# A change to a kernel

A Trainium2 kernel in raw Bass. Each change is traced through the code before it is run; then its result is given, and at the end why.

## The inputs

From the reference program:

~~~python
kernel_name = 'mk_conv_seq_d2_conv_nhwc512_r4_cb8d41'
~~~

The reference program's inputs, by name, type and shape:

~~~text
x: float32 [4, 16, 16, 128]
L0_conv_ln_g: float32 [128]
L0_conv_ln_b: float32 [128]
L0_conv_wq: float32 [128, 128]
L0_conv_bq: float32 [128]
L0_conv_wv: float32 [128, 128]
L0_conv_bv: float32 [128]
L0_conv_dw_w: float32 [128, 1, 7, 7]
L0_conv_dw_b: float32 [128]
L0_conv_pw_w: float32 [2, 128, 1, 1]
L0_conv_mq_w: float32 [128, 128]
L0_conv_mq_b: float32 [128]
L0_conv_mk_w: float32 [128, 128]
L0_conv_mk_b: float32 [128]
L0_conv_mv_w: float32 [128, 128]
L0_conv_mv_b: float32 [128]
L0_conv_mo_w: float32 [128, 128]
L0_conv_mo_b: float32 [128]
L0_conv_mlp_w: float32 [128, 128]
L0_conv_mlp_b: float32 [128]
L1_conv_w1: float32 [2, 8, 16, 16]
L1_conv_b1: float32 [2, 8, 16]
L1_conv_w2: float32 [2, 8, 16, 16]
L1_conv_b2: float32 [2, 8, 16]
~~~

## The kernel

This version passes the check below. Parts that the changes do not touch are left out, as marked.

~~~python
from contextlib import ExitStack
import numpy as np
import concourse.bass as bass
from concourse import mybir
ALU = mybir.AluOpType
ACT = mybir.ActivationFunctionType
F32 = mybir.dt.float32
F32R = mybir.dt.float32r
AX_X = mybir.AxisListType.X
B, H, W, C = 4, 16, 16, 128
P = 128
HEADS, HD = 8, 16
KS, PAD, R = 7, 3, 2
HG = H // R
KEYS = HG * HG
TILES = B * 2
EPS = 1e-5
SPARSITY = 0.01
COORD = 4.0 * 0.5 * (W - 1)
def tile_tokens(par):
    return [(2 * h2 + par, 2 * w2 + half) for half in range(2) for h2 in range(8) for w2 in range(8)]
def frequency_pairs(par):
    first, fixed, second, seen = [], [], [], set()
    for h in range(par, H, 2):
        for v in range(W):
# ... lines 26 to 29 left out
            if a == b:
                fixed.append(a)
            else:
                first.append(a)
                second.append(b)
    return first, fixed, second
PAIRS = [len(frequency_pairs(par)[0]) for par in range(2)]
FIXED = [len(frequency_pairs(par)[1]) for par in range(2)]
SUMS = max(n + f for n, f in zip(PAIRS, FIXED))
CONST_W = {"ident": P, "wsd": 4 * SUMS, "winv": 2 * P, "cas": P, "center": P, "dist": 2 * KEYS, "lower": 1,
           "vmask": P, "rowsum": 32, "block": 8, "half": 8}
CONST = {}
# ... lines 42 to 45 left out
CONST_N = _at
VECTORS = ["ln_g", "ln_b", "dw_b", "bq", "bv", "mq_b", "mk_b", "mv_b", "b2n", "mo_b", "b1k", "b1n",
           "b1s", "b2k", "pw0", "pw1"]
VEC = {n: i for i, n in enumerate(VECTORS)}
PH, CG = R * R, P // (R * R)
SHIFTS = [(a, b) for a in (0, -1, 1, -2) for b in (0, -1, 1, -2)]
CHUNK = 4
VEC0 = P + CG + 2 * PH
EARLY_N = VEC0 + len(VECTORS)
TAPS_N = len(SHIFTS) * PH + CG
WEIGHTS = ["wqT", "mq", "wvT", "mk", "mv", "moT", "mlp"]
LATE = {n: (i * P, (i + 1) * P) for i, n in enumerate(WEIGHTS)}
# ... lines 58 to 62 left out
LATE_N = _at + P
ROWS = ["ln_g", "ln_b", "mlp_b"]
# ... lines 65 to 68 left out
    def cas(n):
        t = np.arange(n)
        a = 2.0 * np.pi * (np.outer(t, t) % n) / n
        return np.cos(a) + np.sin(a)
    cw = cas(W)
    wsd, winv = np.zeros((P, 2, 2 * SUMS)), np.zeros((P, 2, P))
    for par in range(2):
# ... lines 76 to 96 left out
    which = np.arange(P) // KEYS
# ... lines 98 to 102 left out
def picks():
    return np.kron(np.eye(HEADS), np.ones(KEYS)).astype(np.float32)
def reach(shift):
    first = max(0, -shift)
    return first, HG - abs(shift), first + shift
MIX_ORDER = [(0, 0, 0), (0, 0, 1), (1, 0, 0), (4, 1, 0), (4, 1, 1), (1, 0, 1), (0, 1, 0), (0, 1, 1),
             (2, 0, 0), (2, 0, 1), (1, 1, 0), (1, 1, 1), (3, 0, 0), (3, 0, 1), (2, 1, 0), (2, 1, 1),
             (3, 1, 0), (3, 1, 1)]
def build(nc, x_tok, x_chan, early, taps, late, rows, const, pick, out):
    with ExitStack() as ctx:
        def sb(name, shape, dt=F32):
            return ctx.enter_context(nc.sbuf_tensor(name, shape, dt))
        def sem(name):
            return ctx.enter_context(nc.semaphore(name))
# ... lines 117 to 150 left out
        it = sb("it", [C, B, 2, KEYS])
# ... lines 152 to 184 left out
        rd = sb("rd", [C, 2, 2, 2, SUMS])
        pm = sb("pm", [C, 2, 2, 2, 3 * SUMS])
        o1 = sb("o1", [P, 2, 2, 2, 2, P])
        yc = sb("yc", [C, 2, 2, 2, P])
        ys = sb("ys", [C, 2, 2, 2, P])
# ... lines 190 to 192 left out
        bank = [ctx.enter_context(nc.psum_tensor(f"bank{i}", [P, 512], F32)) for i in range(8)]
# ... lines 194 to 202 left out
        def const_ap(name):
            return cs[:, CONST[name][0]:CONST[name][1]]
        def late_ap(name):
            return lw[:, LATE[name][0]:LATE[name][1]]
        def vec(name):
            i = VEC0 + VEC[name]
            return ew[:, i:i + 1]
# ... lines 210 to 218 left out
        wkn = fl[:, 2, :].rearrange("p (h n) -> p h n", h=2)
        low_half, high_half = slice(0, 64), slice(64, P)
        d_x, d_early, d_taps, d_rows, d_const, d_late, d_xc, d_pick, d_out = (
            sem("d_" + n) for n in ("x0", "early", "taps", "rows", "const", "late", "xc", "pick", "out"))
# ... lines 223 to 243 left out
        s_out, s_stats2, s_mv2, s_var2, s_rstd2, s_um, s_u, s_u2, s_ug, s_x1 = (
            sem("s_" + n) for n in ("out", "stats2", "mv2", "var2", "rstd2", "um", "u", "u2", "ug", "x1"))
        s_ctps, s_ct, s_tps, s_rd, s_pm, s_o1, s_o1d, s_yps, s_yc, s_ys, s_ydps, s_yd, s_fps, s_fin = (
            [sem(f"s_{n}{par}") for par in range(2)]
            for n in ("ctps", "ct", "tps", "rd", "pm", "o1", "o1d", "yps", "yc", "ys", "ydps", "yd", "fps", "fin"))
        def tap_chunk(engine, c):
            n = CHUNK * PH
            return engine.tensor_tensor(
                diag[:, CHUNK * c:CHUNK * c + CHUNK].rearrange("p m j n -> p (m j) n"),
                tw[:, n * c:n * c + n].unsqueeze(2).broadcast_to([P, n, CG]),
                tw[:, TAPS_N - CG:TAPS_N].unsqueeze(1).broadcast_to([P, n, CG]), ALU.mult)
        def halves(g, par):
            n = 2 * (PAIRS[par] + FIXED[par])
            o = mix_bank[g][par][:, 512 - 2 * n:512].rearrange("p (a b n) -> p a b n", a=2, b=2)
            return o[:, 0], o[:, 1]
        block = ctx.enter_context(nc.Block())
        @block.sync
        def _(sp):
            for b in range(B):
                sp.dma_start(xt[:, 2 * b:2 * b + 2, :], x_tok[:, 2 * b:2 * b + 2, :]).then_inc(d_x[b], 16)
            sp.dma_start(lw[:, 0:LATE_N], late).then_inc(d_late, 16)
            sp.dma_start(cs[:], const).then_inc(d_const, 16)
            sp.dma_start(pk[:], pick).then_inc(d_pick, 16)
            sp.dma_start(xc[:], x_chan).then_inc(d_xc, 16)
            for g in range(2):
                for par in range(2):
                    sp.wait_ge(s_fin[par], g + 1)
                    sp.dma_start(out[:, 4 * g + par:4 * g + par + 3:2, :],
                                 fin[:, 4 * g + par:4 * g + par + 3:2, :]).then_inc(d_out, 16)
            sp.wait_ge(d_out, 64)
        @block.gpsimd
        def _(pool):
            pool.memset(ones[:], 1.0).then_inc(s_ones, 1)
            pool.memset(spare0[:], 0.0).then_inc(s_spare, 1)
            pool.memset(mhalf[:], -0.5).then_inc(s_mhalf, 1)
            pool.wait_ge(s_mhalf, 1)
            for b in range(B):
                pool.wait_ge(s_var, b + 1)
                pool.tensor_tensor(rstd[:, 2 * b:2 * b + 2], vareps[:, 2 * b:2 * b + 2], mhalf[:, 0:2],
                                   ALU.pow).then_inc(s_rstd, 1)
            pool.wait_ge(d_taps, 16)
            pool.wait_ge(s_xn, 4)
            for c in range(2):
                tap_chunk(pool, c).then_inc(s_diag, 1)
            pool.wait_ge(s_rb, 1)
            pool.wait_ge(s_xn, 2)
            pool.wait_ge(s_xn1, 2)
            pool.tensor_tensor(xg[:, 0:4, :], xn[:, 0:4, :], rb[:, 0:1, :].broadcast_to([P, 4, C]),
                               ALU.mult).then_inc(s_xg, 1)
            pool.wait_ge(s_xg, 1)
            pool.tensor_tensor(xl[:, 0:4, :], xg[:, 0:4, :], rb[:, 1:2, :].broadcast_to([P, 4, C]),
                               ALU.add).then_inc(s_xl, 1)
            pool.wait_ge(d_late, 16)
            w2pair = lw[:, LATE["w2"][0]:LATE["w2T"][1]].rearrange("p (i s n) -> p i s n", i=2, s=2)
            abpair = ab[:].rearrange("p (i s) n -> p i s n", i=2)
            pool.tensor_tensor(abpair[:, :, 0], w2pair[:, :, 0], w2pair[:, :, 1], ALU.add).then_inc(s_ab, 1)
            pool.tensor_tensor(abpair[:, :, 1], w2pair[:, :, 0], w2pair[:, :, 1], ALU.subtract).then_inc(s_ab, 1)
            pool.wait_ge(d_const, 16)
            w1pair = lw[:, LATE["w1"][0]:LATE["w1"][1]].rearrange("p (i n) -> p i n", i=2)
            pool.tensor_tensor(bd1[:], w1pair.unsqueeze(2).broadcast_to([C, 2, 8, 16]),
                               block8.unsqueeze(1).unsqueeze(3).broadcast_to([C, 2, 8, 16]), ALU.mult).then_inc(s_bd1, 1)
            pool.wait_ge(s_ab, 2)
            pool.tensor_tensor(abd[:], ab[:].unsqueeze(2).broadcast_to([C, 4, 8, 16]),
                               half8.unsqueeze(1).unsqueeze(3).broadcast_to([C, 4, 8, 16]), ALU.mult).then_inc(s_abd, 1)
            pool.wait_ge(s_abd, 1)
            pool.tensor_tensor(m1[:], ident, abd[:, 1].rearrange("p a n -> p (a n)"), ALU.add).then_inc(s_m1, 1)
            def low(dst, whole, high, done):
                pool.tensor_tensor(dst, whole, high.bitcast(F32), ALU.subtract).then_inc(done, 1)
            pool.wait_ge(s_wt, 2)
            pool.wait_ge(s_qh, 2)
            low(qlo[:, 0:2], qh[:, 0:2], qhr[:, 0:2], s_qlo)
            def keys(b):
                pool.tensor_tensor(kbd[:, b], ksb[:, b:b + 1, :].broadcast_to([C, HEADS, KEYS]),
                                   block8.unsqueeze(2).broadcast_to([C, HEADS, KEYS]), ALU.mult).then_inc(s_kbd, 1)
            def keys_low(b):
                pool.wait_ge(s_kbr, b)
                pool.wait_ge(s_kbd, b)
                low(klo[:, b], kbd[:, b], kbr[:, b], s_klo)
            pool.wait_ge(s_ksb, 1)
            keys(1)
            keys(2)
            keys_low(1)
            keys(3)
            keys_low(2)
            pool.wait_ge(s_qh2, 2)
            low(qlo[:, 2:4], qh[:, 2:4], qhr[:, 2:4], s_qlo)
            keys_low(3)
            pool.wait_ge(d_xc, 16)
            pool.wait_ge(s_ob, 1)
            tiles = [slice(4 * g, 4 * g + 4) for g in range(2)]
            for t in tiles:
                pool.tensor_tensor(xc[:, t, :], xc[:, t, :], ob[:].unsqueeze(1).broadcast_to([C, 4, P]),
                                   ALU.add).then_inc(s_xc, 1)
            pool.wait_ge(s_iw, 2)
            low(iw[:, 2 * C:3 * C], wmlp, iw[:, C:2 * C], s_iwl)
            for g, t in enumerate(tiles):
                pool.wait_ge(s_xch, g + 1)
                low(xcl[:, t, :], xc[:, t, :], xch[:, t, :], s_xcl)
            for b in range(B):
                pool.wait_ge(s_var2, b + 1)
                pool.tensor_tensor(rstd2[:, 2 * b:2 * b + 2], vareps2[:, 2 * b:2 * b + 2],
                                   mhalf[:, 0:2], ALU.pow).then_inc(s_rstd2, 1)
                if b < 2:
                    pool.wait_ge(s_rows, 1)
                    pool.wait_ge(s_um, 2 * b + 2)
                    pool.tensor_tensor(u[:, 2 * b:2 * b + 2, :], um[:, 2 * b:2 * b + 2, :],
                                       mlp_row[:].unsqueeze(1).broadcast_to([P, 2, C]), ALU.add).then_inc(s_u, 1)
            b1s = vec("b1s")
            for g in range(2):
                for par in range(2):
                    n = PAIRS[par] + FIXED[par]
                    pool.wait_ge(s_pm[par], 2 * g + 2)
                    pool.tensor_scalar(o1[high_half, 0, g, par], pm[low_half, g, par, :, n:n + P], b1s[low_half, 0:1],
                                       0.0, ALU.add, ALU.max).then_inc(s_o1d[par], 1)
                    pool.tensor_scalar(o1[low_half, 1, g, par], pm[high_half, g, par, :, 0:P], b1s[high_half, 0:1],
                                       0.0, ALU.add, ALU.max).then_inc(s_o1d[par], 1)
        @block.scalar
        def _(act):
            act.dma_start(ew[:], early).then_inc(d_early, 16)
            act.dma_start(rr[:], rows).then_inc(d_rows, 16)
            act.dma_start(tw[:], taps).then_inc(d_taps, 16)
            act.wait_ge(s_spare, 1)
            act.activation(spare[:, 0:1], spare0[:, 0:1], ACT.Gelu)
            def normalise(b):
                act.wait_ge(s_nmr, b + 1)
                act.activation(xn[:, 2 * b + 1, :], xt[:, 2 * b + 1, :], ACT.Identity, bias=nmr[:, b:b + 1],
                               scale=rstd[:, 2 * b + 1:2 * b + 2]).then_inc(s_xn1, 1)
            act.wait_ge(d_early, 16)
            for k in range(2):
                act.copy(pwb[:, k, :], vec(f"pw{k}").broadcast_to([C, P])).then_inc(s_pwb, 1)
            normalise(0)
            normalise(1)
            act.wait_ge(s_rbps, 1)
            act.copy(rb[:], ps_t[1][:, 0:3 * C].rearrange("p (a n) -> p a n", n=C)).then_inc(s_rb, 1)
            normalise(2)
            normalise(3)
            act.wait_ge(d_late, 16)
            act.activation(gmlp[:], late_ap("mlp"), ACT.Copy, scale=vec("ln_g")).then_inc(s_gmlp, 1)
            act.wait_ge(d_const, 16)
            act.copy(iw[:, 0:C], ident).then_inc(s_iw, 1)
            act.wait_ge(d_pick, 16)
            act.mul(negpick[:], pk[:], -1.0).then_inc(s_negid, 1)
            act.wait_ge(s_fwps, 1)
            act.copy(fw[:], ps_mix[0][:].rearrange("p (a n) -> p a n", a=4)).then_inc(s_fw, 1)
            act.copy(iw[:, C:2 * C], ps_mix[0][:, 3 * P:4 * P]).then_inc(s_iw, 1)
            act.wait_ge(s_convps, 1)
            act.activation(og[:], ps_t[1][:, 0:256].rearrange("c (b n) -> c b n", b=B), ACT.Gelu,
                           bias=vec("dw_b")).then_inc(s_og, 1)
            act.wait_ge(s_gps, 1)
            act.copy(lw[:, LATE_N:LATE_N + P], ps_s[1][:, 0:P]).then_inc(s_g, 1)
            for n, k in enumerate((1, 0)):
                act.wait_ge(s_off, n + 1)
                act.activation(th[:, k], ps_t[k][:, 0:256].rearrange("p (b n) -> p b n", b=B),
                               ACT.Tanh).then_inc(s_th, 1)
            for i in range(3):
                act.wait_ge(s_dist, min(i, 1) + 1)
                act.activation(absd[:, i], dist[:, min(i, 1)], ACT.Abs,
                               bias=const_ap("lower") if i == 2 else 0.0).then_inc(s_abs, 1)
            def queries(dst, g, done):
                act.wait_ge(s_fb, 1)
                act.wait_ge(s_qhps, g + 1)
                act.activation(dst[:, 2 * g:2 * g + 2], (ps_av, ps_out)[g][:].rearrange("p (b a n) -> p b a n", b=2, a=2),
                               ACT.Identity, bias=fb[:, 0:1]).then_inc(done, 1)
            queries(qhr, 0, s_qh)
            queries(qh, 0, s_qh)
            act.wait_ge(s_itps, 1)
            act.copy(it[:, 1:B], ps_mix[0][:, KEYS:B * KEYS].rearrange("p (b n) -> p b n", b=B - 1)
                     .unsqueeze(2).broadcast_to([C, B - 1, 2, KEYS])).then_inc(s_it, 1)
            act.wait_ge(s_kps, 2)
            act.activation(ksb[:], ps_t[1][:, 0:256].rearrange("p (b n) -> p b n", b=B), ACT.Identity,
                           bias=fb[:, 1:2]).then_inc(s_ksb, 1)
            act.activation(spare[:, 1:2], spare0[:, 0:1], ACT.Exp)
            def keys(b):
                act.wait_ge(s_kbd, b)
                act.copy(kbr[:, b], kbd[:, b]).then_inc(s_kbr, 1)
            def exp(b):
                if b >= 2:
                    act.wait_ge(s_av, b - 1)
                for a in range(2):
                    act.wait_ge(s_st, 2 * b + a + 1)
                    act.activation(pt[:, b % 2, 2 * a:2 * a + 2, :],
                                   ps_t[a][:].rearrange("p (i n) -> p i n", i=2), ACT.Exp).then_inc(s_exp, 1)
            def mlp_scaled(b):
                act.wait_ge(s_rstd2, b + 1)
                for i in range(2):
                    act.activation(um[:, 2 * b + i, :], out_bank[b][:, 256 * i + C:256 * i + 2 * C], ACT.Copy,
                                   scale=rstd2[:, 2 * b + i:2 * b + i + 1]).then_inc(s_um, 1)
            def gelu(b):
                act.wait_ge(*((s_u, b + 1) if b < 2 else (s_u2, 2 * b - 2)))
                t = slice(2 * b, 2 * b + 2)
                act.activation(ug[:, t, :], u[:, t, :], ACT.Gelu).then_inc(s_ug, 1)
            def sums(g, par):
                act.wait_ge(s_ctps[par], 2 * g + 2)
                n = 2 * (PAIRS[par] + FIXED[par])
                act.copy(ct[:, g, par, :, 0:n], mix_bank[g][par][:, 0:2 * n].rearrange("p (b n) -> p b n", b=2)
                         ).then_inc(s_ct[par], 1)
            def turned_max(b):
                if b >= 2:
                    act.wait_ge(s_st, 2 * b - 2)
                act.wait_ge(s_mxtps, b + 1)
                act.copy(mxt[:, b % 2], turn_bank[b][0:HEADS, 0:2 * P]).then_inc(s_mxt, 1)
            def differences(g, par):
                act.wait_ge(s_tps[par], g + 1)
                n = PAIRS[par] + FIXED[par]
                act.copy(rd[:, g, par, :, 0:n], halves(g, par)[1]).then_inc(s_rd[par], 1)
            def relus(g, par):
                act.wait_ge(s_pm[par], 2 * g + 2)
                n = PAIRS[par] + FIXED[par]
                act.activation(o1[low_half, 0, g, par], pm[low_half, g, par, :, 0:P], ACT.Relu,
                               bias=vec("b1k")[low_half]).then_inc(s_o1[par], 1)
                act.activation(o1[high_half, 1, g, par], pm[high_half, g, par, :, n:n + P], ACT.Relu,
                               bias=vec("b1n")[high_half]).then_inc(s_o1[par], 1)
            def back(g, par):
                act.wait_ge(s_ydps[par], g + 1)
                act.copy(yd[:, g, par], mix_bank[g][par][:, 256:512].rearrange("p (b n) -> p b n", b=2)
                         ).then_inc(s_yd[par], 1)
            def products():
                act.wait_ge(s_flps, 1)
                act.copy(fl[:], ps_mix[0][:, 0:3 * P].rearrange("p (a n) -> p a n", a=3)).then_inc(s_fl, 1)
            def residual_high(g):
                act.wait_ge(s_xc, g + 1)
                act.copy(xch[:, 4 * g:4 * g + 4, :], xc[:, 4 * g:4 * g + 4, :]).then_inc(s_xch, 1)
            keys(1)
            turned_max(0)
            queries(qhr, 1, s_qh2)
            products()
            exp(0)
            keys(2)
            queries(qh, 1, s_qh2)
            keys(3)
            turned_max(1)
            exp(1)
            turned_max(2)
            residual_high(0)
            residual_high(1)
            exp(2)
            turned_max(3)
            exp(3)
            mlp_scaled(0)
            gelu(0)
            mlp_scaled(1)
            gelu(1)
            sums(0, 0)
            sums(0, 1)
            gelu(2)
            differences(0, 0)
            gelu(3)
            differences(0, 1)
            relus(0, 0)
            sums(1, 0)
            sums(1, 1)
            relus(0, 1)
            differences(1, 0)
            differences(1, 1)
            relus(1, 0)
            relus(1, 1)
            back(0, 0)
            back(0, 1)
            back(1, 0)
            back(1, 1)
        @block.vector
        def _(dve):
            def statistics(b):
                dve.wait_ge(d_x[b], 16)
                for i in (2 * b, 2 * b + 1):
                    dve.bn_stats(stats[:, i, :], xt[:, i, :]).then_inc(s_stats, 1)
                for i in (2 * b, 2 * b + 1):
                    dve.wait_ge(s_stats, i + 1)
                    dve.bn_aggr(mv[:, i, :], stats[:, i, :]).then_inc(s_mv, 1)
                dve.wait_ge(s_mv, 2 * b + 2)
                dve.tensor_scalar(vareps[:, 2 * b:2 * b + 2], mv[:, 2 * b:2 * b + 2, 1], EPS, None,
                                  ALU.add).then_inc(s_var, 1)
            def normalise(b):
                i = 2 * b
                dve.wait_ge(s_rstd, b + 1)
                dve.tensor_scalar(nmr[:, b:b + 1], mv[:, i + 1, 0:1], rstd[:, i + 1:i + 2], -1.0,
                                  ALU.mult, ALU.mult).then_inc(s_nmr, 1)
                dve.tensor_scalar(xn[:, i, :], xt[:, i, :], mv[:, i, 0:1], rstd[:, i:i + 1],
                                  ALU.subtract, ALU.mult).then_inc(s_xn, 1)
            statistics(0)
            statistics(1)
            normalise(0)
            statistics(2)
            normalise(1)
            statistics(3)
            normalise(2)
            dve.wait_ge(s_colsum, 1)
            dve.wait_ge(d_early, 16)
            for j in range(PH):
                dve.scalar_tensor_tensor(out=qbias[:, j], in0=ps_t[0][:, 0:CG], scalar=ew[:, P + CG + j:P + CG + j + 1],
                                         in1=ew[:, P:P + CG], op0=ALU.mult, op1=ALU.add).then_inc(s_qbias, 1)
            normalise(3)
            dve.wait_ge(s_qbias, PH)
            for g in range(2):
                dve.wait_ge(s_qps, g + 1)
                for j in range(PH):
                    i = P + CG + PH + j
                    dve.scalar_tensor_tensor(
                        out=qp[:, j, 2 * g:2 * g + 2].rearrange("p b h w -> p (b h w)").rearrange("p (t n) -> p t n", n=CG),
                        in0=ps_s[g][:, P * j:P * j + P].rearrange("p (t n) -> p t n", n=CG), scalar=ew[:, i:i + 1],
                        in1=qbias[:, j:j + 1, :].broadcast_to([P, PH, CG]),
                        op0=ALU.mult, op1=ALU.add).then_inc(s_qimg, 1)
            dve.wait_ge(d_taps, 16)
            for c in range(2, 4):
                tap_chunk(dve, c).then_inc(s_diag2, 1)
            dve.wait_ge(s_fbps, 1)
            i = VEC0 + VEC["mq_b"]
            dve.tensor_tensor(fb[:, 0:3], ps_mix[1][:, 0:3], ew[:, i:i + 3], ALU.add).then_inc(s_fb, 1)
            dve.wait_ge(s_rb, 1)
            dve.wait_ge(s_xn1, 4)
            dve.wait_ge(s_xn, 4)
            dve.tensor_tensor(xg[:, 4:8, :], xn[:, 4:8, :], rb[:, 0:1, :].broadcast_to([P, 4, C]),
                              ALU.mult).then_inc(s_xg2, 1)
            dve.wait_ge(s_xg2, 1)
            dve.tensor_tensor(xl[:, 4:8, :], xg[:, 4:8, :], rb[:, 1:2, :].broadcast_to([P, 4, C]),
                              ALU.add).then_inc(s_xl2, 1)
            dve.wait_ge(s_gps, 1)
            dve.wait_ge(s_g, 1)
            dve.tensor_tensor(mlp_row[:], ps_s[1][:, P:2 * P], rb[:, 2, :], ALU.add).then_inc(s_rows, 1)
            for i, k in enumerate((1, 0)):
                dve.wait_ge(s_th, i + 1)
                dve.scalar_tensor_tensor(out=dist[:, i], in0=th[:, k], scalar=COORD,
                                         in1=dconst[:, i:i + 1, :].broadcast_to([P, B, KEYS]),
                                         op0=ALU.mult, op1=ALU.add).then_inc(s_dist, 1)
            for i in range(3):
                dve.wait_ge(s_abs, i + 1)
                dve.tensor_scalar(hat[:, i], absd[:, i], -1.0, 0.0, ALU.add, ALU.min).then_inc(s_hat, 1)
                if i >= 1:
                    dve.wait_ge(s_hat, i + 1)
                    dve.tensor_tensor(wt[:, i - 1], hat[:, 0], hat[:, i], ALU.mult).then_inc(s_wt, 1)
            dve.wait_ge(s_fb3ps, 1)
            dve.tensor_tensor(ob[:], ps_mix[1][:, 0:1], vec("mo_b"), ALU.add).then_inc(s_ob, 1)
            dve.tensor_tensor(fb[:, 3:4], ps_mix[1][:, 1:2], vec("b2n"), ALU.add).then_inc(s_fb3, 1)
            dve.wait_ge(s_it0ps, 1)
            dve.tensor_copy(it[:, 0], ps_s[0][:, 0:KEYS].unsqueeze(1).broadcast_to([C, 2, KEYS])).then_inc(s_it0, 1)
            def row_max(b):
                if b >= 2:
                    dve.wait_ge(s_mxtps, b - 1)
                for q in range(2):
                    dve.wait_ge(s_s, 2 * b + q + 1)
                    dve.tensor_reduce(mx[:, b % 2, q], ps_s[q][:].rearrange("p (i n) -> p i n", n=KEYS),
                                      AX_X, ALU.max).then_inc(s_mx, 1)
            def divide(b):
                dve.wait_ge(s_av, b + 1)
                if b >= 2:
                    dve.wait_ge(s_at, b - 1)
                    dve.wait_ge(s_out, b - 1)
                dve.reciprocal(rs[:, b % 2], av_bank[b % 2][:, 256:512]).then_inc(s_rs, 1)
                dve.wait_ge(s_rs, b + 1)
                dve.tensor_tensor(at[:, b % 2].rearrange("c a n -> c (a n)"), av_bank[b % 2][:, 0:256],
                                  rs[:, b % 2], ALU.mult).then_inc(s_at, 1)
            def keys(dst, b, done):
                dve.scalar_tensor_tensor(out=dst[:, b], in0=ps_av[:, KEYS * b:KEYS * b + KEYS].unsqueeze(1)
                                         .broadcast_to([C, HEADS, KEYS]), scalar=fb[:, 1:2],
                                         in1=block8.unsqueeze(2).broadcast_to([C, HEADS, KEYS]), op0=ALU.add,
                                         op1=ALU.mult).then_inc(done, 1)
            dve.wait_ge(s_kps, 1)
# ... lines 601 to 606 left out
            def z(b, i=None):
                a = out_bank[b][:].rearrange("p (i n) -> p i n", i=2)[:, :, 0:C]
                return a if i is None else a[:, i, :]
            def moments(b):
                t = slice(2 * b, 2 * b + 2)
                dve.wait_ge(s_out, b + 1)
                for i in range(2):
                    dve.bn_stats(stats2[:, 2 * b + i, :], z(b, i)).then_inc(s_stats2, 1)
                for i in (2 * b, 2 * b + 1):
                    dve.wait_ge(s_stats2, i + 1)
                    dve.bn_aggr(mv2[:, i, :], stats2[:, i, :]).then_inc(s_mv2, 1)
                dve.wait_ge(s_mv2, 2 * b + 2)
                dve.tensor_scalar(vareps2[:, t], mv2[:, t, 1], EPS, None, ALU.add).then_inc(s_var2, 1)
            def mlp_in(b):
                dve.wait_ge(s_rstd2, b + 1)
                for i in range(2):
                    dve.scalar_tensor_tensor(out=u[:, 2 * b + i, :], in0=out_bank[b][:, 256 * i + C:256 * i + 2 * C],
                                             scalar=rstd2[:, 2 * b + i:2 * b + i + 1], in1=mlp_row[:],
                                             op0=ALU.mult, op1=ALU.add).then_inc(s_u2, 1)
            def block_out(b):
                t = slice(2 * b, 2 * b + 2)
                dve.wait_ge(s_ug, b + 1)
                dve.tensor_tensor(x1[:, t, :], ug[:, t, :], z(b), ALU.add).then_inc(s_x1, 1)
            def plus_minus(g, par):
                n = PAIRS[par] + FIXED[par]
                t, r = halves(g, par)[0], rd[:, g, par, :, 0:n]
                dve.wait_ge(s_rd[par], g + 1)
                dve.tensor_tensor(pm[:, g, par, :, n:2 * n], t, r, ALU.subtract).then_inc(s_pm[par], 1)
                dve.tensor_tensor(pm[:, g, par, :, 0:3 * n].rearrange("p b (a n) -> p b a n", a=3)[:, :, 0:3:2],
                                  t.unsqueeze(2).broadcast_to([C, 2, 2, n]), r.unsqueeze(2).broadcast_to([C, 2, 2, n]),
                                  ALU.add).then_inc(s_pm[par], 1)
            def threshold(g, par):
                y = mix_bank[g][par][:, 0:256].rearrange("p (b n) -> p b n", b=2)
                dve.wait_ge(s_yps[par], g + 1)
                dve.tensor_scalar(yc[:, g, par], y, lim[:, 0:1], lim[:, 1:2], ALU.max, ALU.min
                                  ).then_inc(s_yc[par], 1)
                dve.wait_ge(s_yc[par], g + 1)
                dve.tensor_tensor(ys[:, g, par], y, yc[:, g, par], ALU.subtract).then_inc(s_ys[par], 1)
            def finish(g, par):
                dve.wait_ge(s_fps[par], g + 1)
                t = slice(4 * g + par, 4 * g + par + 3, 2)
                dve.tensor_tensor(fin[:, t, :], mix_bank[g][par][:, 0:256].rearrange("p (b n) -> p b n", b=2),
                                  x1[:, t, :], ALU.add).then_inc(s_fin[par], 1)
            dve.wait_ge(s_fb3, 1)
            dve.tensor_scalar(lim[:, 0:1], fb[:, 3:4], -1.0, -SPARSITY, ALU.mult, ALU.add).then_inc(s_lim, 1)
            dve.tensor_scalar(lim[:, 1:2], fb[:, 3:4], -1.0, SPARSITY, ALU.mult, ALU.add).then_inc(s_lim, 1)
            dve.wait_ge(s_lim, 2)
            dve.wait_ge(s_rows, 1)
# ... lines 655 to 684 left out
        def _(pe):
            def mm(o, lhsT, rhs, start=True, stop=True):
                return pe.matmul(o, lhsT, rhs, start=start, stop=stop, skip_group_check=True)
            def warm(bank_, n):
                for _ in range(n):
                    mm(bank_[:, 0:P], ones[:], ones[:])
# ... lines 691 to 693 left out
            def part(o, k, lhsT, rhs, start=True):
                return pe.matmul(o, lhsT, rhs, start=start, stop=True, skip_group_check=True,
                                 tile_position=(0, CG * k))
            for k in range(PH):
                q = slice(CG * k, CG * k + CG)
                last = part(ps_t[0][q, 0:CG], k, ones[:, 0:CG], wq[:, q])
            last.then_inc(s_colsum, 1)
            pe.wait_ge(d_rows, 16)
            mm(ps_t[1][:, 0:3 * C], ones[0:1, :], rr[:]).then_inc(s_rbps, 1)
            for g in range(2):
                for i in range(4):
# ... lines 705 to 707 left out
                    for j in range(PH):
                        n = P * j + CG * i
                        for k in range(PH):
                            q = slice(CG * k, CG * k + CG)
                            last = part(ps_s[g][q, n:n + CG], k, xn[:, 4 * g + i, CG * j:CG * j + CG], wq[:, q],
                                        start=(i == 0 and j == 0))
                last.then_inc(s_qps, 1)
            pe.wait_ge(d_late, 16)
            mm(ps_mix[0][:, 0:P], late_ap("wqT"), late_ap("mq"))
# ... lines 717 to 720 left out
            mm(ps_mix[0][:, 3 * P:4 * P], const_ap("center"), gmlp[:], start=False).then_inc(s_fwps, 1)
            mm(ps_mix[1][:, 0:1], late_ap("mq"), vec("bq"))
            mm(ps_mix[1][:, 1:2], late_ap("mk"), vec("bv"), start=False)
            mm(ps_mix[1][:, 2:3], late_ap("mv"), vec("bv"), start=False).then_inc(s_fbps, 1)
            pe.wait_ge(s_rb, 1)
            pe.wait_ge(s_qimg, 2 * PH)
            cps = ps_t[1][:, 0:256].rearrange("c (b h w) -> c b h w", b=B, h=HG)
            for n, (sh, sw) in enumerate(SHIFTS):
                if n % CHUNK == 0:
                    c = n // CHUNK
                    pe.wait_ge(*((s_diag, c + 1) if c < 2 else (s_diag2, c - 1)))
                (oh, nh, ih), (ow, nw, iw_) = reach(sh), reach(sw)
                for j in range(PH):
                    last = part(cps[CG * j:CG * j + CG, :, oh:oh + nh, ow:ow + nw], j, diag[:, n, j, :],
                                qp[:, j, :, ih:ih + nh, iw_:iw_ + nw], start=(n == 0))
            last.then_inc(s_convps, 1)
            pe.wait_ge(s_fw, 1)
            mm(ps_s[1][:, 0:P], late_ap("moT"), wmlp)
            mm(ps_s[1][:, P:2 * P], vec("ln_b").broadcast_to([C, P]), late_ap("mlp"), start=False).then_inc(s_gps, 1)
            def queries(g):
                pe.wait_ge((s_xl, s_xl2)[g], 1)
                for i in range(4):
                    o = (ps_av, ps_out)[g][:, 256 * (i // 2):256 * (i // 2) + 256]
                    last = mm(o.rearrange("p (a m) -> p a m", a=2)[:, :, 64 * (i % 2):64 * (i % 2) + 64], wqq,
                              xl[:, 4 * g + i, :].rearrange("p (h a w) -> p a h w", a=2, w=8), start=(i == 0))
                last.then_inc(s_qhps, 1)
            pe.wait_ge(s_pwb, 2)
            pe.wait_ge(s_qbias, PH)
# ... lines 749 to 755 left out
            mm(ps_mix[1][:, 0:1], late_ap("mo"), fb[:, 2:3])
            mm(ps_mix[1][:, 1:2], m1[:], vec("b2k"), start=False).then_inc(s_fb3ps, 1)
            for i in range(2):
                pe.wait_ge(s_wt, i + 1)
                for b in range(B):
                    for c in range(2):
                        last = pe.matmul((ps_mix[0] if b else ps_s[0])[KEYS * c:KEYS * c + KEYS, KEYS * b:KEYS * b + KEYS],
                                         wt[:, i, b, :], xt[:, 2 * b + i, c:C:2], start=(b < 2 and i == 0),
                                         stop=(i == 1), skip_group_check=True, tile_position=(0, KEYS * c))
                    if i == 1 and b == 0:
                        last.then_inc(s_it0ps, 1)
            last.then_inc(s_itps, 1)
            pe.wait_ge(s_it0, 1)
            pe.wait_ge(s_qh, 2)
# ... lines 770 to 772 left out
            def values_in():
                pe.wait_ge(s_ob, 1)
                pe.wait_ge(s_fb3, 1)
                for b in range(B):
                    last = mm(ps_mix[1][:, P * b:P * b + P], it[:, b].rearrange("c i n -> c (i n)"), wvv,
                              start=(b == 0))
                last.then_inc(s_vps, 1)
            def scores_q(b):
                pe.wait_ge(*((s_kbr, b) if b else (s_kbr0, 1)))
                if b == 0:
                    pe.wait_ge(s_g, 1)
                    pe.wait_ge(s_rows, 1)
                if b == 2:
                    pe.wait_ge(s_qh2, 1)
                if b >= 1:
                    pe.wait_ge(s_mx, 2 * b)
                for q in range(2):
                    mm(ps_s[q][:], qhr[:, b, q, :], kbr[:, b].rearrange("c i n -> c (i n)")).then_inc(s_s, 1)
            def scores_k(b, a):
                def product(i, k, q, start=False):
                    h = 4 * a + 2 * i
                    mm(ps_t[a][:, 256 * i:256 * i + 256], k[:, b, h:h + 2].rearrange("c i n -> c (i n)"),
                       q[:, b].rearrange("c a n -> c (a n)"), start=start, stop=False)
                if b == 0:
                    pe.wait_ge(s_kbd0, 1)
                    if a == 1:
                        pe.wait_ge(s_ksb, 1)
                    for i in range(2):
                        product(i, kbd, qh, start=(i == 0))
                    return
                pe.wait_ge(s_qlo, b // 2 + 1)
                pe.wait_ge(s_exp, 2 * b - 1 + a)
                for i in range(2):
                    product(i, kbr, qhr, start=(i == 0))
                    product(i, kbr, qlo)
                pe.wait_ge(s_klo, b)
                for i in range(2):
                    product(i, klo, qhr)
            def turn_max(b):
                pe.wait_ge(s_mx, 2 * b + 2)
                if b == 0:
                    pe.wait_ge(s_kbd0, 1)
                elif b == 1:
                    pe.wait_ge(s_vbd, 1)
                else:
                    pe.wait_ge(s_mxt, b)
                for q in range(2):
                    last = pe.transpose(turn_bank[b][0:HEADS, P * q:P * q + P], mx[:, b % 2, q], ident)
                last.then_inc(s_mxtps, 1)
            def shift(b):
                if b == 0:
                    pe.wait_ge(s_negid, 1)
                pe.wait_ge(s_mxt, b + 1)
                for a in range(2):
                    for i in range(2):
                        n = P * (2 * a + i)
                        last = mm(ps_t[a][:, 256 * i:256 * i + 256], negpick[:, n:n + P], mxt[:, b % 2], start=False)
                    last.then_inc(s_st, 1)
            def values(b):
                if b == 0:
                    pe.wait_ge(s_vbd, 1)
                    pe.wait_ge(s_mxt, 1)
                elif b == 1:
                    pe.wait_ge(s_fl, 1)
                else:
                    pe.wait_ge(s_at, b - 1)
                pe.wait_ge(s_exp, 2 * b + 2)
                for o, rhs in ((0, None), (256, const_ap("rowsum"))):
                    for i in range(4):
                        lhsT = rhs if rhs is not None else vbd[:, b, 32 * i:32 * i + 32]
                        last = pe.matmul(av_bank[b % 2][32 * i:32 * i + 32, o:o + 256], lhsT, pt[:, b % 2, i, :],
                                         start=(o == 0), stop=True, skip_group_check=True,
                                         tile_position=(0, 32 * i))
                last.then_inc(s_av, 1)
            def residual(b):
                pe.wait_ge(s_xcl, b // 2 + 1)
                if b == 0:
                    pe.wait_ge(s_qh2, 2)
                    pe.wait_ge(s_iwl, 1)
                elif b == 1:
                    pe.wait_ge(s_mxt, 4)
                else:
                    pe.wait_ge(s_mx, 8)
                for par in range(2):
                    t, o = 2 * b + par, out_bank[b][:, 256 * par:256 * par + 256]
                    mm(o, xch[:, t, :], iw[:, 0:2 * C], start=(par == 0), stop=False)
                    mm(o[:, C:2 * C], xch[:, t, :], iw[:, 2 * C:3 * C], start=False, stop=False)
                    mm(o, xcl[:, t, :], iw[:, 0:2 * C], start=False, stop=False)
            def project(b):
                pe.wait_ge(s_at, b + 1)
                for par in range(2):
                    last = mm(out_bank[b][:, 256 * par:256 * par + 256], at[:, b % 2, par], mo_g, start=False)
                last.then_inc(s_out, 1)
            def sums(g, b, par):
                if g == 0:
                    pe.wait_ge(s_exp, 8)
                else:
                    pe.wait_ge(s_at, 3 + par)
                pe.wait_ge(s_x1, 2 * g + b + 1)
                n = 2 * (PAIRS[par] + FIXED[par])
                mm(mix_bank[g][par][:, n * b:n * b + n], x1[:, 4 * g + 2 * b + par, :], wsd[:, par, 0:n],
                   start=(b == 0)).then_inc(s_ctps[par], 1)
            def layer1(g, par):
                pe.wait_ge(s_ct[par], g + 1)
                n = PAIRS[par] + FIXED[par]
                t, r = halves(g, par)
                mm(t, w0, ct[:, g, par, :, 0:n])
                mm(r, w1, ct[:, g, par, :, n:2 * n], start=False).then_inc(s_tps[par], 1)
            def layer2(g, par):
                pe.wait_ge(s_o1[par], 2 * g + 2)
                pe.wait_ge(s_o1d[par], 2 * g + 2)
                for h, q in enumerate((low_half, high_half)):
                    last = pe.matmul(mix_bank[g][par][q, 0:256], wkn[:, h], o1[:, h, g, par].rearrange("p b n -> p (b n)"),
                                     start=True, stop=True, skip_group_check=True, tile_position=(0, 64 * h))
                last.then_inc(s_yps[par], 1)
            def back_c(g, par):
                pe.wait_ge(s_ys[par], g + 1)
                for b in range(2):
                    last = mm(mix_bank[g][par][:, 256 + P * b:256 + P * b + P], ys[:, g, par, b, :], cas,
                              start=(b == 0))
                last.then_inc(s_ydps[par], 1)
            def back_w(g, par):
                pe.wait_ge(s_yd[par], g + 1)
                mm(mix_bank[g][par][:, 0:256], winv[:, par, :], yd[:, g, par].rearrange("p b n -> p (b n)")
                   ).then_inc(s_fps[par], 1)
            def products():
                pe.wait_ge(s_bd1, 1)
                pe.wait_ge(s_m1, 1)
                for i in range(2):
                    mm(ps_mix[0][:, P * i:P * i + P], cas, bd1[:, i].rearrange("p a n -> p (a n)"), start=(i == 0))
                at_, bt_ = (abd[:, i].rearrange("p a n -> p (a n)") for i in (2, 3))
                for h, q in enumerate((low_half, high_half)):
                    o = ps_mix[0][:, 2 * P + 64 * h:2 * P + 64 * h + 64]
                    pe.matmul(o[low_half], at_[:, q], m1[:, q], start=False, stop=True, skip_group_check=True,
                              tile_position=(0, 0))
                    pe.matmul(o[high_half], bt_[:, q], m1[:, q], start=False, stop=False, skip_group_check=True,
                              tile_position=(0, 64))
                    last = pe.matmul(o[high_half], at_[:, q], ident[:, q], start=False, stop=True, skip_group_check=True,
                                     tile_position=(0, 64))
                last.then_inc(s_flps, 1)
            scores_q(0)
            values_in()
            scores_k(0, 0)
            products()
            turn_max(0)
            scores_k(0, 1)
            for b in range(3):
                shift(b)
                if b == 0:
                    scores_q(1)
                if b >= 1:
                    values(b - 1)
                if b == 2:
                    residual(0)
                    project(0)
                scores_k(b + 1, 0)
                turn_max(b + 1)
                if b < 2:
                    scores_q(b + 2)
                scores_k(b + 1, 1)
            values(2)
            shift(3)
            residual(1)
            project(1)
            values(3)
            residual(2)
            project(2)
            residual(3)
            project(3)
            for b in range(2):
                for par in range(2):
                    sums(0, b, par)
            layer1(0, 0)
            layer1(0, 1)
            for b in range(2):
                for par in range(2):
                    sums(1, b, par)
            layer1(1, 0)
            layer1(1, 1)
            layer2(0, 0)
            layer2(0, 1)
            layer2(1, 0)
            back_c(0, 0)
            back_c(0, 1)
            layer2(1, 1)
            back_w(0, 0)
            back_w(0, 1)
            back_c(1, 0)
            back_c(1, 1)
            back_w(1, 0)
            back_w(1, 1)
def lay_out(x, i):
    f = np.ascontiguousarray
    x = np.asarray(x)
    x_tok = f(x.reshape(TILES, P, C).transpose(1, 0, 2))
    xr = x.reshape(B, 8, 2, 8, 2, C)
    x_chan = f(xr.transpose(5, 0, 2, 4, 1, 3).reshape(C, TILES, P))
    vecs = {"ln_g": i["L0_conv_ln_g"], "ln_b": i["L0_conv_ln_b"], "dw_b": i["L0_conv_dw_b"],
            "bq": i["L0_conv_bq"], "bv": i["L0_conv_bv"], "mq_b": i["L0_conv_mq_b"],
            "mk_b": i["L0_conv_mk_b"], "mv_b": i["L0_conv_mv_b"], "mo_b": i["L0_conv_mo_b"],
            "mlp_b": i["L0_conv_mlp_b"],
            "b1k": i["L1_conv_b1"][0], "b1n": i["L1_conv_b1"][1], "b2k": i["L1_conv_b2"][0],
            "b2n": i["L1_conv_b2"][1], "pw0": i["L0_conv_pw_w"][0], "pw1": i["L0_conv_pw_w"][1]}
    vecs = {n: np.asarray(v).reshape(C) for n, v in vecs.items()}
    vecs["b1s"] = np.concatenate([vecs["b1n"][:64], vecs["b1k"][64:]])
    phases = lambda a: np.moveaxis(a.reshape(-1, 4, 2, 8, 2), (2, 4), (1, 2)).reshape(a.shape)
    spread = lambda v: np.tile(v.reshape(PH, CG).T, (PH, 1))
# ... lines 980 to 999 left out
def kernel(**inputs):
    import concourse.bacc as bacc
    from concourse.bass_utils import run_bass_kernel_spmd as run
    inputs = {n: np.asarray(v) for n, v in inputs.items()}
    arrays = lay_out(inputs["x"], inputs)
    nc = bacc.Bacc("TRN2", target_bir_lowering=False, num_devices=1)
    args = [nc.dram_tensor(f"in_{n}", a.shape, F32, kind="ExternalInput").ap() for n, a in arrays.items()]
    out = nc.dram_tensor("out_tiles", (P, TILES, C), F32, kind="ExternalOutput").ap()
    build(nc, *args, out)
    r = run(nc, [{f"in_{n}": a for n, a in arrays.items()}], core_ids=[0])
    o = np.asarray(r.results[0]["out_tiles"]).reshape(2, 8, 8, B, 2, C)
    return np.ascontiguousarray(o.transpose(3, 1, 4, 2, 0, 5).reshape(B, H, W, C))
~~~

## The check

Each version is built for the chip and then run in the instruction-level simulator with its race detector on. The run must end, and the outputs must be finite and agree with the reference within bounds. A version can fail by a data race, a semaphore race, a deadlock, NaN or inf, wrong values, a read of memory that it has not written, or a refusal by the build. The simulator fills memory that was never written with NaN and refuses most reads of bytes that still belong to an earlier tile. The race detector takes semaphore waits and drains, with what follows from them, as order. Queue order serves between TensorE's matmuls and transposes, except in the row-tile case below; on another engine it does not order a compute instruction's write after an earlier compute instruction's read, whatever the distance. It also counts as data races, when nothing orders them, two engines on one PSUM bank and 32-partition quadrant, reads included; two matmuls from different row tiles of one tiling mode into one bank and quadrant; and two Pool instructions in which different Q7 cores both read or both write the same 16 partitions, the cores being counted from each operand's start partition. A wait on an engine's compute instruction covers its earlier compute instructions. Most reads of SBUF or PSUM bytes last written under another tensor's name are refused, padding included.

## Change 1, to the kernel above

~~~diff
--- before.py
+++ after.py
@@ -355,8 +355,9 @@
                     pool.wait_ge(s_pm[par], 2 * g + 2)
                     pool.tensor_scalar(o1[high_half, 0, g, par], pm[low_half, g, par, :, n:n + P], b1s[low_half, 0:1],
                                        0.0, ALU.add, ALU.max).then_inc(s_o1d[par], 1)
-                    pool.tensor_scalar(o1[low_half, 1, g, par], pm[high_half, g, par, :, 0:P], b1s[high_half, 0:1],
-                                       0.0, ALU.add, ALU.max).then_inc(s_o1d[par], 1)
+                    if (g, par) != (1, 1):
+                        pool.tensor_scalar(o1[low_half, 1, g, par], pm[high_half, g, par, :, 0:P],
+                                           b1s[high_half, 0:1], 0.0, ALU.add, ALU.max).then_inc(s_o1d[par], 1)
         @block.scalar
         def _(act):
             act.dma_start(ew[:], early).then_inc(d_early, 16)
@@ -453,6 +454,9 @@
                                bias=vec("b1k")[low_half]).then_inc(s_o1[par], 1)
                 act.activation(o1[high_half, 1, g, par], pm[high_half, g, par, :, n:n + P], ACT.Relu,
                                bias=vec("b1n")[high_half]).then_inc(s_o1[par], 1)
+                if (g, par) == (1, 1):
+                    act.activation(o1[low_half, 1, g, par], pm[high_half, g, par, :, 0:P], ACT.Relu,
+                                   bias=vec("b1s")[high_half]).then_inc(s_o1d[par], 1)
             def back(g, par):
                 act.wait_ge(s_ydps[par], g + 1)
                 act.copy(yd[:, g, par], mix_bank[g][par][:, 256:512].rearrange("p (b n) -> p b n", b=2)
@@ -489,9 +493,9 @@
             differences(0, 0)
             gelu(3)
             differences(0, 1)
-            relus(0, 0)
             sums(1, 0)
             sums(1, 1)
+            relus(0, 0)
             relus(0, 1)
             differences(1, 0)
             differences(1, 1)
~~~

### Trace

1. The hunks, in order.
   - Pool tail: the second `tensor_scalar`, which writes `o1[low_half, 1, g, par]` and increments `s_o1d[par]`, is skipped for (1,1).
   - ACT `relus`: at (1,1) a third activation writes `o1[low_half, 1, 1, 1]` from `pm[high_half, 1, 1, :, 0:P]` with bias `vec("b1s")[high_half]`, and increments `s_o1d[1]`.
   - ACT queue: `relus(0, 0)` moves behind `sums(1, 0)` and `sums(1, 1)`.

2. Operands of the new activation. Input and bias start at partition 64 and the output at partition 0, each 64 partitions, all in SBUF and fp32. The Trainium skill's ScalarE page gives `func(scale * in + bias)` with a per-partition pointer bias, so Relu with bias equals the old add followed by max with 0.0. The column ranges are those of the removed Pool instruction. Legal, with the same values.

3. Who writes those bytes first? `pm` comes from `plus_minus(1, 1)`, and `act.wait_ge(s_pm[par], 2 * g + 2)` is a wait for 4 on `s_pm[1]`, covering both DVE writes. `ew` is covered by ACT's `act.wait_ge(d_early, 16)`. The `o1` block for (1,1) has its own g and par indices, so no earlier reader holds it. Pool writes `o1[high_half, 0, 1, 1]`, and ACT's other two write `[low_half, 0]` and `[high_half, 1]`: four distinct blocks. Closed.

4. Does the moved `relus(0, 0)` make a cycle? `sums(1, par)` waits for `s_ctps[par]` of 4, from PE `sums(1, b, par)`. Those need `s_x1` of 3 and 4, hence gelu(2) and gelu(3), both earlier on ACT. On PE they stand before `layer2(0, 0)`, the first consumer of relus(0,0). DVE's call order is left out, but in the passing code `threshold(0, 0)` needs `layer2(0, 0)`, which stands after PE `sums(1, ...)`. So block_out(3) must already precede that threshold. No cycle follows. `relus(0, 0)` still precedes `relus(1, 0)`, so `s_o1[0]` reaches 2, then 4.

5. Totals on `s_o1d`. For par 0: Pool gives 2 at g=0 and 2 at g=1, total 4. For par 1: Pool gives 2 at (0,1) and 1 at (1,1), and ACT gives 1, total 4. The waits `pe.wait_ge(s_o1d[par], 2 * g + 2)` are for 2 and 4, so the last one needs every increment and cannot pass early. No hang from the count.

6. Is the earlier wait, `layer2(0, 1)` on `s_o1d[1]` of 2, met only by Pool's two (0,1) increments? There are now two producers. Suppose Pool has done the first (0,1) instruction, value 1, with the second pending. ACT's increment from (1,1) would make it 2, and PE would read `o1[low_half, 1, 0, 1]` unwritten or in flight. `s_o1[1]` of 2 comes from ACT's relus(0,1) and does not cover that Pool write.

7. Can ACT's increment be that early? ACT reaches it through differences(1,0), differences(1,1), relus(1,0) and relus(1,1). `differences(1, 1)` waits for `s_tps[1]` of 2 from `layer1(1, 1)`, which is before `layer2(0, 0)` on PE. `relus(1, 0)` and `relus(1, 1)` wait only on `s_pm`. None of these waits on Pool's (0,1) output, and the first `back`, which would, stands after relus(1,1).

8. The one remaining route is DVE: `plus_minus(1, 1)` waits on `s_rd[1]` alone. If `threshold(0, 1)` were queued ahead of it, its wait on `s_yps[1]` of 1 would place layer2(0,1) before ACT's increment and close the question. A `threshold(0, 0)` ahead would not, since layer2(0,0) waits only on `s_o1d[0]`, and Pool does (0,1) after (0,0). The DVE call list is left out, so this order cannot be confirmed. In the printed code nothing closes it.

9. The wait for 4 has Pool's third and ACT's increment unordered with each other, but both are needed for it, so it is harmless. Pool's third follows its own first two, also harmless.

10. Forecast: operands, values and progress hold. The riskiest point is the shared `s_o1d[1]`: the wait for 2 can be met by Pool's first increment plus ACT's late one, and no printed line orders them. A semaphore race is the likelier outcome; a pass remains if the omitted DVE order puts threshold(0,1) before plus_minus(1,1).

Verdict before the run: it fails with a semaphore race (chance of passing: 39 in 100).

### Result

The version failed with a semaphore race.

~~~text
SemaphoreRace: PE (I-1080) waits for semaphore $217 s_o1d1 >= 2, which can be met by Pool (I-148) (incremented it to 1), Pool (I-149) (incremented it to 2) and also by Pool (I-148) (incremented it to 1), Pool (I-149) (incremented it to 2), Pool (I-154) (incremented it to 4): on hardware the wait may pass after either.
~~~

## Why change 1 failed

Another version passed the same check. Against the failing version:

~~~diff
--- before.py
+++ after.py
@@ -456,7 +456,7 @@
                                bias=vec("b1n")[high_half]).then_inc(s_o1[par], 1)
                 if (g, par) == (1, 1):
                     act.activation(o1[low_half, 1, g, par], pm[high_half, g, par, :, 0:P], ACT.Relu,
-                                   bias=vec("b1s")[high_half]).then_inc(s_o1d[par], 1)
+                                   bias=vec("b1s")[high_half]).then_inc(s_o1[par], 1)
             def back(g, par):
                 act.wait_ge(s_ydps[par], g + 1)
                 act.copy(yd[:, g, par], mix_bank[g][par][:, 256:512].rearrange("p (b n) -> p b n", b=2)
@@ -496,9 +496,9 @@
             sums(1, 0)
             sums(1, 1)
             relus(0, 0)
-            relus(0, 1)
             differences(1, 0)
             differences(1, 1)
+            relus(0, 1)
             relus(1, 0)
             relus(1, 1)
             back(0, 0)
@@ -883,8 +883,9 @@
                 mm(t, w0, ct[:, g, par, :, 0:n])
                 mm(r, w1, ct[:, g, par, :, n:2 * n], start=False).then_inc(s_tps[par], 1)
             def layer2(g, par):
-                pe.wait_ge(s_o1[par], 2 * g + 2)
-                pe.wait_ge(s_o1d[par], 2 * g + 2)
+                last = (g, par) == (1, 1)
+                pe.wait_ge(s_o1[par], 5 if last else 2 * g + 2)
+                pe.wait_ge(s_o1d[par], 3 if last else 2 * g + 2)
                 for h, q in enumerate((low_half, high_half)):
                     last = pe.matmul(mix_bank[g][par][q, 0:256], wkn[:, h], o1[:, h, g, par].rearrange("p b n -> p (b n)"),
                                      start=True, stop=True, skip_group_check=True, tile_position=(0, 64 * h))
~~~

The message names PE's wait `s_o1d1 >= 2`, which is `layer2(0, 1)`: `pe.wait_ge(s_o1d[par], 2 * g + 2)` with g = 0. Pool I-148 and I-149 bring the count to 1 and 2. Pool I-154 is shown bringing it to 4, so one increment in between made it 3. The message does not name it, but the printed code gives `s_o1d[1]` just three Pool increments, I-148, I-149 and I-154, so it is the added ACT line ending `.then_inc(s_o1d[par], 1)` at (1,1).

Before the change all four increments of `s_o1d[1]` came from Pool, so 2 always meant both (0,1) blocks. With ACT as a second producer, one Pool increment plus ACT's also makes 2. Nothing orders them: ACT's relus(1,1) waits on `s_pm[1]` only.

The deciding rule is the check's: an increment that a wait did not count, and that could stand in for one that it counted, must be ordered after the wait or after the increments that it counted, and ACT's is ordered after neither. The repair sends ACT's increment to `s_o1[par]` and gives the last `layer2` waits of 5 and 3; it also moves `relus(0, 1)` behind the two differences, which touches no increment of `s_o1d`. ACT makes 2 + 3 = 5 on `s_o1[1]`, Pool 2 + 1 = 3 on `s_o1d[1]`; one producer each, a real cure.

A chip could be harmed (not run): the Trainium skill's architecture page says engines run in parallel and synchronise only through semaphores, so the matmul could read `o1[low_half, 1, 0, 1]` before Pool wrote it.

The trace in hindsight. Step 6 decided it: two producers on `s_o1d[1]` and a wait for 2 that Pool's first plus ACT's can meet; step 7 showed no printed wait that stops it. Step 8 has one false phrase: "layer2(0,0) waits only on `s_o1d[0]`". It also waits for `s_o1[0]` of 2, from ACT's relus(0,0); its conclusion stands, since that does not cover Pool's (0,1) output either.

Step 8's open doubt rested on the left-out DVE calls. The result settles it: I-154 needs `s_pm[1]` of 4, so if it may come before PE's wait passes, no `threshold(0, 1)` stands ahead of `plus_minus(1, 1)`. The same inference leaves ACT's increment free to be early.

To carry over. When part of a job moves to another engine but keeps its semaphore, check every earlier, smaller wait on that semaphore, and not just the final total: a late increment from the new engine may stand in for a pending one of the old engine.
